# A change to a kernel

A Trainium2 kernel in raw Bass. Each change is traced through the code before it is run; then its result is given, and at the end why.

## The inputs

From the reference program:

~~~python
kernel_name = 'mk_decoder_preln_d1_seqx_r8_217c9c'
~~~

The reference program's inputs, by name, type and shape:

~~~text
x: float32 [64, 128, 128]
ctx_1024: float32 [64, 77, 128]
mask_BxSxS2_if1: int32 [64, 128, 77]
L0_attn_Wq: float32 [128, 128]
L0_attn_Wk: float32 [128, 128]
L0_attn_Wv: float32 [128, 128]
L0_attn_Wff: float32 [128, 128]
L0_attn_bff: float32 [128]
L0_xattn_Wq: float32 [128, 128]
L0_xattn_bq: float32 [128]
L0_xattn_Wk: float32 [128, 128]
L0_xattn_bk: float32 [128]
L0_xattn_Wv: float32 [128, 128]
L0_xattn_bv: float32 [128]
L0_xattn_Wo: float32 [128, 128]
L0_xattn_bo: float32 [128]
L0_ffn_Wp: float32 [128, 128]
L0_ffn_sim_matrix: float32 [8, 128]
L0_ffn_temperature: float32 []
L0_ffn_W1: float32 [8, 128, 512]
L0_ffn_b1: float32 [8, 512]
L0_ffn_W2: float32 [8, 512, 128]
L0_ffn_b2: float32 [8, 128]
~~~

## The kernel

This version passes the check below. Parts that the changes do not touch are left out, as marked.

~~~python
import concourse.bass as bass
from concourse import mybir
from contextlib import ExitStack
from math import exp, prod
F32 = mybir.dt.float32
F32R = mybir.dt.float32r
BF16 = mybir.dt.bfloat16
I32 = mybir.dt.int32
U32 = mybir.dt.uint32
ALU = mybir.AluOpType
ACT = mybir.ActivationFunctionType
AX = mybir.AxisListType
B, S, D = 64, 128, 128
# ... lines 14 to 16 left out
NS = 4
NB = B // NS
T = NS * S
# ... lines 20 to 24 left out
HG = H // NG
GP = 64
KM = GP + KS + 3
# ... lines 28 to 59 left out
STAGES = (7, EARLY_BLOCKS, 13, 15, NB)
WITHIN = (22, 29, 33, 37, NT)
NSTAGE = len(STAGES) - 1
LATE_N = NT - EARLY
PIECES = ((0, 2), (2, 4), (4, 6), (6, 7), (7, 9), (9, 11), (11, 13), (13, 15), (15, 16))
TAIL = 7
ADD_FROM = 24
NX = 4
DEEP_FROM = 8
AHEAD_FROM = EARLY + 1
OUT_AFTER = {29: 0, 31: 1, 33: 2, 35: 3, 37: 4, 38: 5}
# ... lines 71 to 78 stand in the diff
        self.sem, self.per, self.base = sem, per, base
    def val(self, block, k=None):
        return block * self.per + (self.base + (self.per if k is None else k))
def program(nc, x, ctx_in, mask, Wq, Wk, Wv, Wff, bff, xWq, xbq, xWk, xbk, xWv, xbv, xWo, xbo,
            Wp, WpT, sim, temp, W12, out):
    ctx = ExitStack()
    with ctx:
        place_of = {}
        def sb(name, shape, dt=F32):
            tile = ctx.enter_context(nc.sbuf_tensor(name, shape, dt))
            place_of[name] = nc.sbuf_base - prod(shape[1:]) * (2 if dt == BF16 else 4)
# ... lines 90 to 92 left out
        def sem(name, per=1):
# ... lines 94 to 96 left out
        x_v = x.rearrange("(n s) p d -> n p s d", s=NS)
# ... lines 98 to 102 left out
        stk = {n: [dram(f"stk_{n}{i}", [3, D, cols], BF16) for i in range(2)]
               for n, cols in (("q", T), ("k", T), ("cq", T), ("ck", TC))}
# ... lines 105 to 109 left out
        w_q, w_k, w_v, w_ff = (sb(n, [128, 128]) for n in ("w_q", "w_k", "w_v", "w_ff"))
# ... lines 111 to 124 left out
        qkbig = sb("qkbig", [128, 4 * HG * T], BF16)
        cbig = sb("cbig", [128, 2 * H * (TC + T)], BF16)
# ... lines 127 to 130 left out
        xin, xagain = sa("xin", [128, NS, D]), sa("xagain", [128, NS, D])
        cin = sa("cin", [SC, NS, D])
        mk = sa("mk", [SC, NS, S], I32)
        mbT = sa("mbT", [SC, T], BF16)
        xres, x2, x3 = (sa(n, [128, NS, D]) for n in ("xres", "x2", "x3"))
        x2res = pair("x2res", [128, NS, D])
        xn = {n: sa(f"xn_{n}", [128, NS, D]) for n in ("1", "2")}
        xnT = {n: sa(f"xnT_{n}", [128, T]) for n in ("1", "2", "3")}
# ... lines 139 to 144 left out
        parts = {n: sa(f"parts_{n}", [128, 3, T], BF16) for n in ("q", "k", "cq")}
        parts["ck"] = sa("parts_ck", [128, 3, TC], BF16)
        parts["m"] = parts["cm"] = sa("parts_m", [3 * H, T], BF16)
        place = {n: (2, 1, 0) if n in ("k", "ck") else (0, 1, 2) for n in parts}
        rest = {n: sa(f"rest_{n}", [128, T]) for n in ("q", "k")}
        rest["cq"] = rest["q"]
        rest["ck"] = sa("rest_ck", [128, TC])
        def stacks(tile, at, rows, heads, cols):
            return [tile[0:rows, at + i * heads * cols:at + (i + 1) * heads * cols].rearrange("p (h t) -> p h t", h=heads)
                    for i in range(2)]
        qs, ks = stacks(qkbig, 0, KM, HG, T), stacks(qkbig, 2 * HG * T, KM, HG, T)
        cks, cqs = stacks(cbig, 0, CR, H, TC), stacks(cbig, 2 * H * TC, CR, H, T)
# ... lines 157 to 159 left out
        probs = [sa(f"probs{i}", [128, T]) for i in range(4)]
        oT = dict.fromkeys("sc", sa("oT", [128, NO, T]))
        rden = {n: sa(f"rden_{n}", [128, NS, H]) for n in ("s", "c")}
        on = dict.fromkeys("sc", sa("on", [128, NS, H, DH]))
        onT = dict.fromkeys("sc", sa("onT", [128, T]))
# ... lines 165 to 187 left out
        xh, xl = ([over(f"{n}{i}", old) for i, old in enumerate(olds)] for n, olds in (("xh", ("xnT_1", "xin")), ("xl", ("xn_1", "rest_k"))))
# ... lines 189 to 200 left out
        def piece_of(m):
            lo, hi = PIECES[m]
            return slice(4 * lo, 4 * hi), slice(lo * T, hi * T), 4 * (hi - lo)
        const_in = sem("const_in")
# ... lines 205 to 209 left out
        x_in, c_in, mk_in = sem("x_in", 16), sem("c_in", 16), sem("mk_in", 16)
# ... lines 211 to 215 left out
        ln_ok = {n: sem(f"ln{n}_ok", NS) for n in "123"}
        ONE = ("x1T", "x2T", "x3T", "cT", "q", "k", "v", "cq", "ck", "cv", "m", "cm", "onT_s", "onT_c",
               "y_s", "y_c", "pj0", "pj1", "rank")
        filled = {n: sem(f"{n}_filled") for n in ONE}
        drained = {n: sem(f"{n}_drained") for n in ONE}
# ... lines 221 to 224 left out
        part2 = {n: sem(f"{n}_part2") for n in part1}
        part3 = {n: sem(f"{n}_part3") for n in part1}
        split = {n: sem(f"{n}_split", 4) for n in ("m", "cm")}
        dumped = {n: sem(f"{n}_dumped", 16) for n in ("q", "k", "cq", "ck")}
# ... lines 229 to 258 left out
        y12_in = [follow(s, 32) for s in (x_in, xa_in)]
# ... lines 260 to 262 left out
        CONSTS = [(w_q, Wq), (w_k, Wk), (w_v, Wv), (w_ff, Wff), (cw_q, xWq), (cw_k, xWk), (cw_v, xWv), (cw_o, xWo),
# ... lines 264 to 268 left out
        widths = dict(cnt=E, need=E, full=E, seg=32, segs0=32, segs1=32, starts=17, skips=16, over=16, levels=E * 5 + 1,
                      snap=E * NSTAGE, tls=E, ends=E, pre=E, rest_rows=E, base_i=E, cum=E * E,
                      more=E * (B * S // TS), past=EARLY * 16, red=LATE_N, iota2=LATE_N, row_base=LATE_N, tab_f=2 * NT)
        at = {n: sum(list(widths.values())[:k]) for k, n in enumerate(widths)}
        scrap = sb("scrap", [128, sum(widths.values())])
        (cnt, need, full, seg, segs0, segs1, starts, skips, over_n, levels, snap, tls, ends, pre, rest_rows, base_i, cum, more, past,
         red, iota2, row_base, tab_f) = (scrap[:, at[n]:at[n] + w] for n, w in widths.items())
# ... lines 276 to 281 left out
        seg_l, segs0_l, segs1_l = (over(f"{n}_l", "probs3", 0, F32, (128, 512))[:, 64 * k:64 * k + 64]
                                   for k, n in enumerate(("seg", "segs0", "segs1")))
        need_l, starts_l, skips_l = (over(f"{n}_l", "probs3", 0, F32, (128, 512))[:, 192 + 48 * k:240 + 48 * k]
                                     for k, n in enumerate(("need", "starts", "skips")))
        bv_x = scrap[:, 0:128]
        below = sb("below", [128, E, E])
        def out_bank(b, k):
            return 1 - k if b == NB - 1 else k
        def gate_bank(b):
            return 1 if b == NB - 1 else 0
        def gate_of(t):
# ... lines 293 to 300 stand in the diff
            return max((j for j in range(i) if buffer_of(j) == buffer_of(i)), default=None)
        def hi32(ap):
            return ap.bitcast(F32)
        def stage_of(m):
            return STAGES.index(min(b for b in STAGES if b >= PIECES[m][1]))
        def results_of(m, k):
            c, rows, n = piece_of(m)
            return y12_d[k * B * S + rows.start:k * B * S + rows.stop].rearrange("(p c) d -> p c d", c=n)
        def written(engine, m):
            upto = WITHIN[stage_of(m)]
            for k in range(NY):
# ... lines 312 to 315 left out
        def on_(b):
            return not isinstance(b, int) or 0 <= b < NB
        def steps(engine, body, after={}):
# ... lines 319 to 322 left out
        def wait_block(engine, s, b, k=None):
            if on_(b):
                engine.wait_ge(s.sem, s.val(b, k))
# ... lines 326 to 328 left out
        with nc.Block() as block:
            @block.sync
            def _(sp):
                def constants():
                    for dst, src in CONSTS[::2]:
                        sp.dma_start(dst[:], src).then_inc(const_in.sem, 16)
                    sp.wait_ge(ident_ok.sem, 7)
                    for b in range(2):
                        for g in range(NG):
                            ones_under(ks[b], GP * g + KS, slice(0, HG))
                        if b == 0:
                            sp.wait_ge(ln_ok["1"].sem, ln_ok["1"].val(0))
                            sp.dma_start(xin[:], x_v[1]).then_inc(x_in.sem, 16)
# ... lines 342 to 344 left out
                def dump(n, b):
                    sp.wait_ge(part3[n].sem, part3[n].val(b))
                    sp.dma_start(stk[n][b % 2].rearrange("c r t -> r c t"), parts[n][:]).then_inc(dumped[n].sem, 16)
# ... lines 348 to 351 left out
                def stack(n, b, dst):
                    sp.wait_ge(dumped[n].sem, dumped[n].val(b))
# ... lines 354 to 359 left out
                def stack_cross(n, b, dst):
                    sp.wait_ge(dumped[n].sem, dumped[n].val(b))
                    for place, skip in RUNS:
                        left = 3 - skip
                        some = slice(0, left) if n == "cq" else slice(skip, 3)
                        row, view = SC + DH * place, stk[n][b % 2][some].rearrange("c (i g j) t -> g (c i) j t", i=DH, g=NG)
                        for g in range(NG):
                            sp.dma_start(dst[row:row + DH * left, g * HG:(g + 1) * HG, :], view[g]).then_inc(stacked[n].sem, 16)
                def fold(b, dst):
                    sp.wait_ge(drained["m"].sem, drained["m"].val(b))
                    for c in range(3):
# ... lines 371 to 377 stand in the diff
                            if (n, t) != ("ck", 1):
                                stack_cross(n, t - 1, dst[1 - par])
                    if on_(t):
                        wait_block(sp, mb_ok, t - 1)
                        sp.dma_start(mk[:], mask_v[t]).then_inc(mk_in.sem, 16)
                    if on_(t - 3):
                        sp.wait_ge(drained["y_c"].sem, drained["y_c"].val(t - 3))
                        sp.dma_start(x3_v[t - 3], x3[:]).then_inc(x3_st.sem, 16)
                    if on_(t + 2):
                        dump("q", t + 2)
                        dump("k", t + 2)
                    if on_(t):
# ... lines 390 to 398 stand in the diff
                        for n, dst in (("q", qs), ("k", ks)):
                            wait_block(sp, st_f["s"], t)
                            stack(n, t + 2, dst[par])
                    if on_(t + 1):
                        if t + 1 >= FOLDS_ACT:
                            fold(t + 1, qs[1 - par])
                        wait_block(sp, filled["cT"], t)
# ... lines 406 to 411 stand in the diff
                    if t == 0:
                        stack_cross("ck", 0, cks[0])
                    if on_(t):
                        dump("cq", t)
                    if t in BURSTS:
                        for i in range(BURSTS[t][1], BURSTS[t][1] + 2):
                            load(i)
                def load(i):
                    if i == 0:
                        sp.wait_ge(tab_ok.sem, 1)
# ... lines 422 to 499 left out
            def _(pool):
# ... lines 501 to 521 left out
                def power(n, b):
                    pool.wait_ge(ln_st[n].sem, ln_st[n].val(b))
                    wait_block(pool, ln_ok[n], b - 1)
                    nc.gpsimd.tensor_scalar(lnve[n][:], lnmv[n][:, :, 1], LN_EPS, None, ALU.add).then_inc(ln_rs[n].sem, 1)
                    nc.gpsimd.tensor_scalar(lnnm[n][:], lnmv[n][:, :, 0], -1.0, None, ALU.mult).then_inc(ln_rs[n].sem, 1)
                    pool.wait_ge(ln_rs[n].sem, ln_rs[n].val(b, 2))
                    nc.gpsimd.tensor_tensor(out=lnrs[n][:], in0=lnve[n][:], in1=mhalf[:], op=ALU.pow)\
                        .then_inc(ln_rs[n].sem, 1)
                    pool.wait_ge(ln_rs[n].sem, ln_rs[n].val(b))
                    nc.gpsimd.tensor_tensor(out=lnnm[n][:], in0=lnnm[n][:], in1=lnrs[n][:], op=ALU.mult)\
                        .then_inc(ln_nm[n].sem, 1)
# ... lines 533 to 550 left out
                def third(n, b):
                    pool.wait_ge(part2[n].sem, part2[n].val(b))
                    nc.gpsimd.tensor_tensor(out=parts[n][:, place[n][2], :], in0=rest[n][:], in1=parts[n][:, 1, :],
                                            op=ALU.subtract).then_inc(part3[n].sem, 1)
                def twin(b, row):
                    pool.wait_ge(ln_ok["3"].sem, ln_ok["3"].val(b))
                    nc.gpsimd.tensor_copy(row[:, :, 1, 0:D], row[:, :, 0, 0:D]).then_inc(twin_ok.sem, 1)
                    nc.gpsimd.iota(row[:, :, :, D].bitcast(I32), pattern=[[S, NS], [B * S, 2]], base=b * T, channel_multiplier=1)\
# ... lines 559 to 599 left out
                def body(t, par):
# ... lines 601 to 610 left out
                    if on_(t - 1):
                        if t == 1:
                            pool.wait_ge(gate_set.sem, 7)
                        wait_block(pool, drained["y_c"], t - 3)
                        pool.wait_ge(drained["y_s"].sem, drained["y_s"].val(t - 1))
                        residual(x2res[1 - par], x2, bo_b, x2res_ok)
                    if t < NB and on_(t - 4):
                        enlist(t - 4, 1, "s", 6)
                    if on_(t - 3):
                        power("3", t - 3)
                    if t < NB and on_(t - 4):
# ... lines 622 to 642 stand in the diff
                        lo, hi = BURSTS[t]
                        for i in range(lo, hi):
                            rows(t - 4, 4 * (i - lo), 4 * (i - lo) + 4, i)
                        result_rows(t)
                    elif on_(t - 3):
# ... lines 648 to 654 stand in the diff
                    if on_(t):
                        wait_block(pool, mask_ok, t - 1)
                        pool.wait_ge(mk_in.sem, mk_in.val(t))
                        pool.nop(nofuse=True)
                        nc.gpsimd.tensor_scalar(out=mbT[:].rearrange("k (s p) -> k s p", s=NS), in0=mk[:], scalar1=0.0,
# ... lines 660 to 665 stand in the diff
                        .then_inc(preset["ck"].sem, 1)
                def first_places():
                    pool.wait_ge(ident_ok.sem, 9)
                    places(0)
                def numbers():
                    pool.wait_ge(const_in.sem, 16 * len(CONSTS))
                    pool.wait_ge(gate_set.sem, 4)
                    nc.gpsimd.tensor_tensor(out=sim_rn[:], in0=sim_ss[:], in1=mhalf[0:E, 0:1], op=ALU.pow)\
                        .then_inc(iotas.sem, 1)
                    nc.gpsimd.iota(iota_r[:], pattern=[[REGION, E]], base=0, channel_multiplier=0,
                                   allow_small_or_imprecise_dtypes=True).then_inc(iotas.sem, 1)
# ... lines 677 to 707 left out
                for i in range(LATE, NT):
# ... lines 709 to 711 left out
                    if i == 5:
                        rows(NB - 2, 4, 6, i)
                        power("3", NB - 1)
# ... lines 715 to 739 left out
            def _(act):
                for dst, src in CONSTS[1::2]:
                    act.dma_start(dst[:], src).then_inc(const_in.sem, 16)
                def evac(dst, n, b, bank, cols=T, rows=128):
                    act.wait_ge(filled[n].sem, filled[n].val(b))
                    nc.scalar.activation(dst, wb[bank][0:rows, 0:cols], ACT.Copy).then_inc(drained[n].sem, 1)
                def first(n, b, bias=None):
                    p = parts[n]
                    act.wait_ge(filled[n].sem, filled[n].val(b))
                    src = wb[BANK[n]][0:p.shape[0], 0:p.shape[2]]
                    if bias is None:
                        i = nc.scalar.activation(p[:, place[n][0], :], src, ACT.Copy)
                    else:
                        i = nc.scalar.activation(p[:, place[n][0], :], src, ACT.Identity, bias=bias[:, 0:1])
                    i.then_inc(part1[n].sem, 1)
                def fold(b, dst):
                    act.wait_ge(drained["cm"].sem, drained["cm"].val(b))
                    for c in range(3):
                        act.dma_start(dst[CS + c:CS + c + 1, :, :], parts["cm"][H * c:H * (c + 1), :]).then_inc(stacked["cm"].sem, 16)
                def first_folds(b, dst):
                    act.wait_ge(drained["m"].sem, drained["m"].val(b))
                    for c in range(3):
                        for g in range(NG):
                            row, head = GP * g + KS + c, H * c + HG * g
                            act.dma_start(dst[row:row + 1, :, :], parts["m"][head:head + HG, :]).then_inc(stacked["m"].sem, 16)
                def second(n, b):
                    act.wait_ge(drained[n].sem, drained[n].val(b))
                    nc.scalar.activation(parts[n][:, 1, :], rest[n][:], ACT.Copy).then_inc(part2[n].sem, 1)
                def normalise(n, b, src, s):
                    if s == 0:
                        act.wait_ge(ln_nm[n].sem, ln_nm[n].val(b))
                    to = xrow[b % 2][:, s, 0, 0:D] if n == "3" else xn[n][:, s, :]
                    nc.scalar.activation(to, src[:, s, :], ACT.Identity, bias=lnnm[n][:, s:s + 1],
                                         scale=lnrs[n][:, s:s + 1]).then_inc(ln_ok[n].sem, 1)
# ... lines 774 to 780 left out
                            nc.scalar.activation(probs[e % 4][0:rows], sc_a[e % 2][0:rows], ACT.Exp, scale=scale)\
                                .then_inc(exp_ok[n].sem, 1)
                            if e == 11:
                                out_T(n, b, 0)
                        between(u)
                    if on_(b):
                        out_T(n, b, 1)
                def out_T(n, b, k):
                    act.wait_ge(pv_ok[n].sem, pv_ok[n].val(b, 8 * k + 8))
                    nc.scalar.activation(oT[n][:, k, :], pv[k][:], ACT.Copy).then_inc(oT_ok[n].sem, 1)
                def body(t, par):
# ... lines 792 to 800 stand in the diff
                            evac(parts["cm"][:], "cm", t - 2, 0, rows=3 * H)
                        if u == (5 if t < NB else 7) and on_(t - 1):
                            if t == 1:
                                act.wait_ge(preset["cv"].sem, 4)
                            act.wait_ge(filled["cv"].sem, filled["cv"].val(t - 1))
                            nc.scalar.activation(in_pair(cvaug[1 - par])[0:SC, :, :, 0:DH],
                                                 wb[0][0:SC, :].rearrange("p (q g i) -> p q g i", g=NG, i=DH),
                                                 ACT.Copy).then_inc(drained["cv"].sem, 1)
                        if u == 7 and t < NB and on_(t - 2):
# ... lines 810 to 834 stand in the diff
                        if 0 <= u < 0 + NS and on_(t - 3) and t <= NB:
                            norm3(t - 3, u)
                        if u == 4 and on_(t):
                            evac(onT["s"][:], "onT_s", t, 1)
                        if u == gate_of(t)["turned"] and on_(t - 3):
# ... lines 840 to 858 stand in the diff
                            context_queries(t, u - 15)
                        if t in OPENED and u == OPENED[t][1] + 1:
                            high(OPENED[t][0])
                            if t == NB + 1:
                                split_w(LATE)
                    attend("s", t, 128, float(D) ** -0.5, in_x)
                    if t in BURSTS:
                        burst(*BURSTS[t])
                    attend("c", t - 2, SC, float(DH) ** -0.5, in_y)
                    if on_(t) and t > 0:
                        second("cq", t)
# ... lines 870 to 875 stand in the diff
                    if k == 2:
                        first("cq", b, bq_c)
                    if b == 0 and k == 4:
                        second("cq", b)
                def turned(b):
                    evac(xnT["3"][:], "x3T", b, gate_bank(b))
                def squares(b, half):
                    n = f"pj{half}"
                    act.wait_ge(filled[n].sem, filled[n].val(b))
                    for k in range(2):
                        s, a = 2 * half + k, (D + E) * k
# ... lines 887 to 895 left out
                def norm3(b, s):
# ... lines 897 to 900 left out
                    normalise("3", b, x3, s)
# ... lines 902 to 948 left out
                def last_block(i, c):
                    b = NB - 1
                    if (i, c) == (4, 0):
                        evac(onT["c"][:], "onT_c", b, 1)
# ... lines 953 to 971 left out
            def _(dve):
# ... lines 973 to 983 left out
                def stats(n, b, src):
                    wait_block(dve, ln_nm[n], b - 1)
                    for s in range(NS):
                        i = nc.vector.bn_stats(lnst[n][:, s, :], src[:, s, :])
                    i.then_inc(ln_st[n].sem, 1)
                    dve.wait_ge(ln_st[n].sem, ln_st[n].val(b, 1))
                    dve.nop(nofuse=True)
                    for s in range(NS):
                        i = nc.vector.bn_aggr(lnmv[n][:, s, :], lnst[n][:, s, :])
                    i.then_inc(ln_st[n].sem, 1)
                def remainder(n, b, bias=None):
                    p, r = parts[n], rest[n]
                    dve.wait_ge(part1[n].sem, part1[n].val(b))
                    src = wb[BANK[n]][0:p.shape[0], 0:p.shape[2]]
                    if bias is None:
                        i = nc.vector.tensor_tensor(out=r[:], in0=src, in1=p[:, place[n][0], :], op=ALU.subtract)
                    else:
                        i = nc.vector.scalar_tensor_tensor(out=r[:], in0=src, scalar=bias[:, 0:1], in1=p[:, place[n][0], :],
                                                           op0=ALU.add, op1=ALU.subtract)
                    i.then_inc(drained[n].sem, 1)
# ... lines 1004 to 1060 left out
                def weigh(b):
# ... lines 1062 to 1064 left out
                    dve.wait_ge(ln_ok["3"].sem, ln_ok["3"].val(b))
# ... lines 1066 to 1089 left out
                def masks(b, dst, k):
# ... lines 1091 to 1095 left out
                    nc.vector.tensor_copy(dst[0:SC, k * n:(k + 1) * n, :], mbT[:].unsqueeze(1).broadcast_to([SC, n, T]))\
                        .then_inc(mask_ok.sem, 1)
                def body(t, par):
                    def in_x(u):
                        if u < NO and on_(t - 3):
                            divide("c", t - 3, u)
                        if u in MASKS and on_(t - 1):
                            masks(t - 1, cqs[1 - par], MASKS.index(u))
                        if u == 6 and on_(t - 3):
                            wait_block(dve, x3_st, t - 4)
                            add_residual("c", t - 3, x2res[1 - par], x3)
# ... lines 1107 to 1121 stand in the diff
                        if u < NO and on_(t):
                            divide("s", t, u)
                        if u == 6 and on_(t):
                            wait_block(dve, x2res_ok, t - 1)
# ... lines 1126 to 1132 stand in the diff
                            choose(t - 3)
                        if u == gate_of(t)["mark"] and on_(t - 3):
                            mark(t - 3)
                        if u == gate_of(t)["weigh"] and on_(t - 3):
                            weigh(t - 3)
                        if u == gate_of(t)["route"] and on_(t - 3):
                            route(t - 3)
                        if u == 18 and on_(t) and t > 0:
                            wait_block(dve, part3["q"], t + 2)
                            remainder("cq", t, bq_c)
                        if t - 3 == EARLY_BLOCKS - 1 and u == 17:
# ... lines 1144 to 1152 left out
                            split_both(LATE)
                        if t == NB + 1 and u == 17:
                            divide("c", NB - 1, 0)
                        if u == 3 and t in BURSTS:
                            result(BURSTS[t][1] - 1)
                    def in_x_too(u):
                        in_x(u)
                        if t - 3 == EARLY_BLOCKS and 0 < u < 10:
                            early_table(u)
                        if u == 2 and t in BURSTS:
                            split_both(BURSTS[t][0])
# ... lines 1164 to 1169 stand in the diff
                    maxima("cm", t - 1, SC, in_y)
                def low(i):
                    dve.wait_ge(xh_ok.sem, xh_ok.val(i))
                    nc.vector.tensor_tensor(out=xl[i % 2], in0=x_bank[:], in1=hi32(xh[i % 2]), op=ALU.subtract)\
                        .then_inc(xl_ok.sem, 1)
                def split_w(i):
                    dve.wait_ge(w_in[i % NW].sem, w_in[i % NW].val(i // NW))
                    if i >= NY:
                        dve.wait_ge(yT_ok.sem, yT_ok.val(i - NY))
                    nc.vector.tensor_copy(bias[i % NY][:], wraw[i % NW][:, F + FC * D:F + FC * D + FC + 1]).then_inc(bias_ok.sem, 1)
                    dve.wait_ge(wh_ok.sem, wh_ok.val(i))
# ... lines 1181 to 1190 left out
                def split_both(i):
                    if i == 0:
                        dve.wait_ge(dumped["cq"].sem, dumped["cq"].val(NB - 1))
# ... lines 1194 to 1266 left out
                def steps_between(out, first):
                    n = out.shape[1]
                    step(nc.vector.tensor_tensor(out=out, in0=first[:, 1:n + 1], in1=first[:, 0:n], op=ALU.subtract))
# ... lines 1270 to 1409 left out
                def gate():
                    dve.wait_ge(const_in.sem, 16 * len(CONSTS))
# ... lines 1412 to 1439 left out
                def last_block(i, c):
# ... lines 1441 to 1446 left out
                    if (i, c) == (4, 3):
                        stats("3", b, x3)
# ... lines 1449 to 1471 left out
            def _(pe):
# ... lines 1473 to 1479 left out
                def transposes(n, b, bank, pieces, rows):
                    claim(bank, n, b)
                    for j, src in enumerate(pieces):
                        w = src.shape[0]
                        i = nc.tensor.transpose(wb[bank][0:rows, j * w:(j + 1) * w], src, ident[0:w, 0:w])
                    i.then_inc(filled[n].sem, 1)
                def product(n, b, lhsT, rhs, cols):
                    claim(BANK[n], n, b)
                    nc.tensor.matmul(wb[BANK[n]][:, 0:cols], lhsT, rhs, start=True, stop=True).then_inc(filled[n].sem, 1)
# ... lines 1489 to 1527 left out
                    i.then_inc(pv_ok[n].sem, 1)
                def beside(attn, maxi, between):
                    for u in range(STEPS):
                        if maxi and u < UNITS:
                            scores(maxi[0], maxi[1], u, *maxi[2:])
                        if attn:
                            n, b, qst, kst, va, cols, last = attn
                            if LEAD <= u < UNITS + LEAD:
                                shifted(n, b, u - LEAD, qst, kst, cols)
                            if u >= LEAD + 2 and u % 2 == 0:
                                values(n, b, u - LEAD - 3, va, last)
# ... lines 1539 to 1544 stand in the diff
                        transposes("x2T", b, 1, [xn["2"][:, s, :] for s in range(NS)], 128)
                    if k == 2:
                        pe.wait_ge(drained["x2T"].sem, drained["x2T"].val(b))
                        product("cq", b, cw_q[:], xnT["2"][:], T)
                def maxima_T(n, b):
                    claim(BANK[n], n, b)
                    pe.wait_ge(split[n].sem, split[n].val(b))
                    for s in range(NS):
                        i = nc.tensor.matmul(wb[BANK[n]][0:3 * H, s * S:(s + 1) * S],
                                             third_m[:, s].rearrange("p c h -> p (c h)"), identb[:], start=True, stop=True)
                    i.then_inc(filled[n].sem, 1)
# ... lines 1556 to 1570 left out
                def body(t, par):
                    def in_x(u):
                        if u < NO and on_(t - 3):
                            outputs_T("c", t - 3, u)
                        if u == 3 and on_(t - 3):
                            divided_T("c", t - 3)
                        if u == 4 and t >= NB and on_(t - 2):
                            maxima_T("cm", t - 2)
                        if u == (4 if t < NB else 6) and on_(t - 1):
                            by_token("cv", t - 1, 0, cT, cw_v[:], D, SC)
                        if u == 5 and on_(t - 3):
                            project("c", t - 3, cw_o)
                        if u == 6 and t < NB and on_(t - 2):
# ... lines 1584 to 1605 stand in the diff
                        if u == 3 and on_(t):
                            divided_T("s", t)
                        if u == gate_of(t)["turn"] and on_(t - 3):
                            turn3(t - 3)
                        if u == 5 and on_(t):
                            project("s", t, w_ff)
                        if u == 6 and on_(t + 1) and t >= FOLDS_ACT - 1:
# ... lines 1613 to 1620 stand in the diff
                            count_before(t - 3)
                        if t in OPENED and u == OPENED[t][1]:
                            front(OPENED[t][0])
                        if t == NB + 1 and u == 16:
                            outputs_T("c", NB - 1, 0)
                        if u == 2 and t in BURSTS:
                            back(BURSTS[t][1] - 1)
                    if t == -1:
                        for u in range(STEPS):
                            in_x(u)
                    attn = maxi = None
                    wait_block(pe, max_ok["cm"], t - 2)
                    if on_(t):
                        pe.wait_ge(drained["v"].sem, drained["v"].val(t))
                        pe.wait_ge(stacked["m"].sem, stacked["m"].val(t))
                        attn = ("s", t, qs[par], ks[par], vaug[par], S, ("c", t - 3))
                    if on_(t + 1):
# ... lines 1638 to 1641 left out
                        maxi = ("m", t + 1, qs[1 - par], ks[1 - par], S)
# ... lines 1643 to 1651 left out
                    if on_(t + 1) and t < FOLDS_ACT - 1:
# ... lines 1653 to 1676 left out
                def turn3(b):
                    pe.wait_ge(ln_ok["3"].sem, ln_ok["3"].val(b))
                    transposes("x3T", b, gate_bank(b), [xrow[b % 2][:, s, 0, 0:D] for s in range(NS)], 128)
                def gate_scores(b, half):
# ... lines 1681 to 1683 left out
                    for k in range(2):
                        s = 2 * half + k
                        i = nc.tensor.matmul(wb[half][:, (D + E) * k:(D + E) * (k + 1)], xnT["3"][:, s * S:(s + 1) * S],
# ... lines 1687 to 1732 left out
                def rest(i, c):
# ... lines 1734 to 1737 left out
                def tile(i, before, behind, between=None):
# ... lines 1739 to 1743 left out
                    if before is not None:
                        down(before, 2)
                        rest(before, 2)
# ... lines 1747 to 1749 left out
                    if before is not None:
                        down(before, 3)
                        rest(before, 3)
# ... lines 1753 to 1761 left out
                    rest(i, 0)
# ... lines 1763 to 1765 left out
                    rest(i, 1)
                def last_half(i):
                    for c in (2, 3):
                        down(i, c)
                        rest(i, c)
# ... lines 1771 to 1797 left out
def kernel(x, ctx_1024, mask_BxSxS2_if1, L0_attn_Wq, L0_attn_Wk, L0_attn_Wv, L0_attn_Wff, L0_attn_bff, L0_xattn_Wq,
# ... lines 1799 to 1810 left out
    arrays = {
        "x": a(x), "ctx": a(ctx_1024), "mask": a(mask_BxSxS2_if1).transpose(0, 2, 1),
        "Wq": a(L0_attn_Wq).T[:, by_place], "Wk": a(L0_attn_Wk).T[:, by_place], "Wv": a(L0_attn_Wv).T[:, by_slot],
        "Wff": a(L0_attn_Wff).T[by_slot], "bff": a(L0_attn_bff),
        "xWq": a(L0_xattn_Wq).T[:, by_place], "xbq": a(L0_xattn_bq)[by_place],
        "xWk": a(L0_xattn_Wk).T[:, by_place], "xbk": a(L0_xattn_bk)[by_place],
        "xWv": a(L0_xattn_Wv).T[:, by_slot], "xbv": a(L0_xattn_bv)[by_slot], "xWo": a(L0_xattn_Wo).T[by_slot], "xbo": a(L0_xattn_bo),
        "Wp": a(L0_ffn_Wp), "WpT": a(L0_ffn_Wp).T, "sim": a(L0_ffn_sim_matrix),
# ... lines 1819 to 1831 left out
~~~

## The check

Each version is built for the chip and then run in the instruction-level simulator with its race detector on. The run must end, and the outputs must be finite and agree with the reference within bounds. A version can fail by a data race, a semaphore race, a deadlock, NaN or inf, wrong values, a read of memory that it has not written, or a refusal by the build. The simulator fills memory that was never written with NaN and refuses most reads of bytes that still belong to an earlier tile.

## Change 1, to the kernel above

~~~diff
--- before.py
+++ after.py
@@ -71,8 +71,9 @@
 GATE = dict(turn=4, turned=5, scores=(8, 9), squares=(8, 9), choose=12, mark=13, odds=14, count=15, weigh=15, route=16)
 LAST_GATE = dict(turn=0, turned=1, scores=(2, 5), squares=(3, 6), choose=9, mark=10, odds=11, count=11, weigh=12, route=12)
 SELF = dict(turn=8, q=10, k=13)
-FIRST_SELF = dict(turn=5, q=7, k=10)
+CROSS_SELF = dict(turn=4, q=6, k=9)
 FOLDS_ACT = 3
+NONE = -9
 OPENED = {NB - 1: (0, 17), NB: (2, 17), NB + 1: (4, 13)}
 class Steps:
     def __init__(self, sem, per, base=0):
@@ -293,8 +294,14 @@
             return LAST_GATE if t == NB + 1 else GATE
         def buffer_of(i):
             return i % 2 if i < DEEP_FROM else i % NX
-        def self_of(t):
-            return FIRST_SELF if t == 0 else SELF
+        def v_step(t):
+            return 2 if t in (-1, 0) else 12
+        def self_block(t, cross):
+            if cross:
+                return t + 3 if t in (-1, 0) else NONE
+            return NONE if t in (0, 1) else t + 2
+        def self_steps(cross):
+            return CROSS_SELF if cross else SELF
         def of_tiles(i):
             return buffer_of(i), sum(buffer_of(j) == buffer_of(i) for j in range(i))
         def before_in_buffer(i):
@@ -371,7 +378,12 @@
                         for g in range(NG):
                             row, head = GP * g + KS + c, H * c + HG * g
                             sp.dma_start(dst[row:row + 1, :, :], parts["m"][head:head + HG, :]).then_inc(stacked["m"].sem, 16)
+                def next_input(b):
+                    wait_block(sp, ln_ok["1"], b - 1)
+                    sp.dma_start(xin[:], x_v[b]).then_inc(x_in.sem, 16)
                 def body(t, par):
+                    if t == -1:
+                        next_input(2)
                     if on_(t - 1):
                         for n, dst in (("ck", cks), ("cq", cqs)):
                             wait_block(sp, st_f["c"], t - 3)
@@ -390,9 +402,8 @@
                         wait_block(sp, stacked["ck"], t - 1)
                         sp.nop(nofuse=True)
                         dump("ck", t)
-                    if on_(t + 3) and t + 3 != 1:
-                        wait_block(sp, ln_ok["1"], t + 2)
-                        sp.dma_start(xin[:], x_v[t + 3]).then_inc(x_in.sem, 16)
+                    if on_(t + 3) and t + 3 not in (1, 2, 3):
+                        next_input(t + 3)
                     if on_(t + 2):
                         if t + 2 == 1:
                             sp.wait_ge(max_f["m"].sem, max_f["m"].val(0, 1))
@@ -406,6 +417,9 @@
                         sp.dma_start(cin[:], ctx_v[t + 1]).then_inc(c_in.sem, 16)
                         wait_block(sp, xres_ok, t)
                         sp.dma_start(xagain[:], x_v[t + 1]).then_inc(xa_in.sem, 16)
+                        if t == -1:
+                            fold(0, qs[0])
+                            next_input(3)
                     if t == NB - 1:
                         load(0)
                         load(1)
@@ -622,21 +636,29 @@
                         enlist(t - 4, 2, "s", 11)
                     if t == 1:
                         third("cq", 0)
-                    if on_(t + 2):
+                    if on_(self_block(t, False)):
                         third("q", t + 2)
+                    if t == 0:
+                        power("1", 3)
                     if on_(t):
                         third("ck", t)
-                    if on_(t + 2):
-                        pool.wait_ge(drained["k"].sem, drained["k"].val(t + 2))
-                        nc.gpsimd.tensor_copy(parts["k"][:, 1, :], rest["k"][:]).then_inc(part2["k"].sem, 1)
-                        third("k", t + 2)
+                    if on_(self_block(t, False)):
+                        keys(t + 2)
+                    if t == -1:
+                        power("1", 2)
                     if on_(t + 1):
                         shares("m", t + 1)
+                    if on_(self_block(t, True)):
+                        third("q", t + 3)
+                    if t == -1:
+                        keys(2)
                     if t < NB and on_(t - 4):
                         enlist(t - 4, 3, "c", 2)
                         enlist(t - 4, 4, "c", 5)
                     if on_(t):
                         power("2", t)
+                    if t == 0:
+                        keys(3)
                     if t < NB and on_(t - 4):
                         enlist(t - 4, 5, "c", 9)
                     if t in BURSTS:
@@ -648,7 +670,7 @@
                         norms(t - 3)
                     if t < NB and on_(t - 4):
                         enlist(t - 4, 6, "c", 12)
-                    if on_(t + 3):
+                    if on_(t + 3) and t not in (-1, 0):
                         power("1", t + 3)
                     if t < NB and on_(t - 4):
                         enlist(t - 4, 7, "c", 15)
@@ -660,6 +682,10 @@
                                                 scalar2=MASKED, op0=ALU.is_equal, op1=ALU.mult).then_inc(mb_ok.sem, 1)
                         if t > 0:
                             third("cq", t)
+                def keys(b):
+                    pool.wait_ge(drained["k"].sem, drained["k"].val(b))
+                    nc.gpsimd.tensor_copy(parts["k"][:, 1, :], rest["k"][:]).then_inc(part2["k"].sem, 1)
+                    third("k", b)
                 def places(i):
                     nc.gpsimd.tensor_copy(cks[i][0:SC].rearrange("p h (s k) -> p (h s) k", k=SC),
                                           identb[0:SC, 0:SC].unsqueeze(1).broadcast_to([SC, H * NS, SC]))\
@@ -792,9 +818,10 @@
                     def in_x(u):
                         if t == 1:
                             context_queries(0, u - 1)
-                        at = 0 if t == 0 else 2
-                        if at <= u < at + NS and on_(t + 2):
-                            normalise("1", t + 2, xin, u - at)
+                        if 2 <= u < 2 + NS and on_(self_block(t, False)):
+                            normalise("1", t + 2, xin, u - 2)
+                        if t == 0 and 10 <= u < 10 + NS:
+                            normalise("1", 3, xin, u - 10)
                         if u == 4 and on_(t - 3):
                             evac(onT["c"][:], "onT_c", t - 3, 1)
                         if u == 5 and t >= NB and on_(t - 2):
@@ -810,25 +837,14 @@
                             evac(parts["cm"][:], "cm", t - 2, 0, rows=3 * H)
                         if u == (8 if t < NB else 6) and on_(t - 2):
                             fold(t - 2, cqs[par])
-                        if u == self_of(t)["turn"] and on_(t + 2):
-                            evac(xnT["1"][:], "x1T", t + 2, 0)
                         if u == 9 and on_(t):
                             evac(cT[:], "cT", t, 1, TC)
                         if u == 10 and t == -2:
                             act.wait_ge(const_in.sem, 16 * len(CONSTS))
-                        if u == self_of(t)["q"] and on_(t + 2):
-                            if t + 2 >= 1:
-                                act.wait_ge(dumped["q"].sem, dumped["q"].val(t + 1))
-                            first("q", t + 2)
+                        projections(self_block(t, False), False, u)
                         if u == 11 and on_(t):
                             wait_block(act, dumped["ck"], t - 1)
                             first("ck", t, bk_c)
-                        if u == self_of(t)["q"] + 2 and on_(t + 2):
-                            second("q", t + 2)
-                        if u == self_of(t)["k"] and on_(t + 2):
-                            if t + 2 >= 1:
-                                act.wait_ge(dumped["k"].sem, dumped["k"].val(t + 1))
-                            first("k", t + 2)
                         if u == 13 and on_(t):
                             second("ck", t)
                     def in_y(u):
@@ -840,19 +856,23 @@
                             turned(t - 3)
                         if u == (7 if t >= FOLDS_ACT - 1 else 0) and on_(t + 1):
                             evac(parts["m"][:], "m", t + 1, 0, rows=3 * H)
-                        if u == 0 and on_(t + 1) and t + 1 < FOLDS_ACT:
+                        if u == 0 and 0 < t + 1 < FOLDS_ACT:
                             first_folds(t + 1, qs[1 - par])
+                        if t == -1 and u == 1:
+                            for s in range(NS):
+                                normalise("1", 2, xin, s)
                         if u in gate_of(t)["squares"] and on_(t - 3):
                             squares(t - 3, gate_of(t)["squares"].index(u))
                         if 10 <= u < 10 + NS and on_(t):
                             normalise("2", t, x2, u - 10)
-                        if u == 13 and on_(t + 2):
+                        if u == v_step(t) + 1 and on_(t + 2):
                             if t + 2 == 0:
                                 act.wait_ge(preset["v"].sem, 4)
                             act.wait_ge(filled["v"].sem, filled["v"].val(t + 2))
                             nc.scalar.activation(in_pair(vaug[par])[:, :, :, 0:DH],
                                                  wb[0][:].rearrange("p (q g i) -> p q g i", g=NG, i=DH),
                                                  ACT.Copy).then_inc(drained["v"].sem, 1)
+                        projections(self_block(t, True), True, u)
                         if u == gate_of(t)["odds"] and on_(t - 3):
                             odds(t - 3)
                         if on_(t) and t > 0:
@@ -870,6 +890,20 @@
                     if t in BURSTS or t + 1 in BURSTS:
                         if t <= NB:
                             split_w(OPENED[t][0])
+                def projections(b, cross, u):
+                    at = self_steps(cross)
+                    if u == at["turn"] and on_(b):
+                        evac(xnT["1"][:], "x1T", b, 0)
+                    if u == at["q"] and on_(b):
+                        if b >= 1:
+                            act.wait_ge(dumped["q"].sem, dumped["q"].val(b - 1))
+                        first("q", b)
+                    if u == at["q"] + 2 and on_(b):
+                        second("q", b)
+                    if u == at["k"] and on_(b):
+                        if b >= 1:
+                            act.wait_ge(dumped["k"].sem, dumped["k"].val(b - 1))
+                        first("k", b)
                 def context_queries(b, k):
                     if k == 0:
                         evac(xnT["2"][:], "x2T", b, 1)
@@ -1107,15 +1141,18 @@
                         if u == 7 and on_(t - 3):
                             stats("3", t - 3, x3)
                         if t == 1 and u == 4:
-                            wait_block(dve, part3["q"], 2)
+                            wait_block(dve, part3["q"], 3)
                             remainder("cq", 0, bq_c)
-                        if u == self_of(t)["q"] + 1 and on_(t + 2):
+                        if t == 0 and u == 3:
+                            dve.wait_ge(x_in.sem, x_in.val(3))
+                            stats("1", 3, xin)
+                        if u == SELF["q"] + 1 and on_(self_block(t, False)):
                             wait_block(dve, part3["cq"], t - 1)
                             remainder("q", t + 2)
                         if u == 12 and on_(t):
                             wait_block(dve, part3["ck"], t - 1)
                             remainder("ck", t, bk_c)
-                        if u == self_of(t)["k"] + 1 and on_(t + 2):
+                        if u == SELF["k"] + 1 and on_(self_block(t, False)):
                             wait_block(dve, part3["k"], t + 1)
                             remainder("k", t + 2)
                     def in_y(u):
@@ -1126,7 +1163,12 @@
                             add_residual("s", t, xres, x2)
                         if u == 7 and on_(t):
                             stats("2", t, x2)
-                        if u == 10 and on_(t + 3):
+                        if u == CROSS_SELF["q"] + 1 and on_(self_block(t, True)):
+                            remainder("q", t + 3)
+                        if u == CROSS_SELF["k"] + 1 and on_(self_block(t, True)):
+                            wait_block(dve, part3["k"], t + 2)
+                            remainder("k", t + 3)
+                        if u == 10 and on_(t + 3) and t not in (-1, 0):
                             dve.wait_ge(x_in.sem, x_in.val(t + 3))
                             stats("1", t + 3, xin)
                         if u == gate_of(t)["choose"] and on_(t - 3):
@@ -1164,6 +1206,8 @@
                     if t == -1:
                         for u in range(STEPS):
                             in_x(u)
+                        dve.wait_ge(x_in.sem, x_in.val(2))
+                        stats("1", 2, xin)
                     maxima("m", t + 1, S, in_x_too if t != -1 else None)
                     if t in BURSTS:
                         burst(*BURSTS[t])
@@ -1539,6 +1583,18 @@
                                 values(n, b, u - LEAD - 2, va, last)
                         if between is not None:
                             between(u)
+                def projections(b, cross, u):
+                    at = self_steps(cross)
+                    if u == at["turn"] and on_(b):
+                        pe.wait_ge(ln_ok["1"].sem, ln_ok["1"].val(b))
+                        transposes("x1T", b, 0, [xn["1"][:, s, :] for s in range(NS)], 128)
+                    if u == at["q"] and on_(b):
+                        pe.wait_ge(drained["x1T"].sem, drained["x1T"].val(b))
+                        if b == 0:
+                            pe.wait_ge(const_in.sem, 16 * len(CONSTS))
+                        product("q", b, w_q[:], xnT["1"][:], T)
+                    if u == at["k"] and on_(b):
+                        product("k", b, w_k[:], xnT["1"][:], T)
                 def context_queries(b, k):
                     if k == 0:
                         pe.wait_ge(ln_ok["2"].sem, ln_ok["2"].val(b))
@@ -1584,22 +1640,13 @@
                             maxima_T("cm", t - 2)
                         if t == 1:
                             context_queries(0, u)
-                        if u == self_of(t)["turn"] and on_(t + 2):
-                            pe.wait_ge(ln_ok["1"].sem, ln_ok["1"].val(t + 2))
-                            transposes("x1T", t + 2, 0, [xn["1"][:, s, :] for s in range(NS)], 128)
                         if u == 9 and on_(t):
                             pe.wait_ge(c_in.sem, c_in.val(t))
                             transposes("cT", t, 1, [cin[:, s, :] for s in range(NS)], 128)
-                        if u == self_of(t)["q"] and on_(t + 2):
-                            pe.wait_ge(drained["x1T"].sem, drained["x1T"].val(t + 2))
-                            if t == -2:
-                                pe.wait_ge(const_in.sem, 16 * len(CONSTS))
-                            product("q", t + 2, w_q[:], xnT["1"][:], T)
                         if u == 11 and on_(t):
                             pe.wait_ge(drained["cT"].sem, drained["cT"].val(t))
                             product("ck", t, cw_k[:], cT[:], TC)
-                        if u == self_of(t)["k"] and on_(t + 2):
-                            product("k", t + 2, w_k[:], xnT["1"][:], T)
+                        projections(self_block(t, False), False, u)
                     def in_y(u):
                         if u < NO and on_(t):
                             outputs_T("s", t, u)
@@ -1613,8 +1660,9 @@
                             maxima_T("m", t + 1)
                         if u in gate_of(t)["scores"] and on_(t - 3):
                             gate_scores(t - 3, gate_of(t)["scores"].index(u))
-                        if u == 12 and on_(t + 2):
+                        if u == v_step(t) and on_(t + 2):
                             by_token("v", t + 2, 0, xnT["1"], w_v[:], D, S)
+                        projections(self_block(t, True), True, u)
                         if on_(t) and t > 0:
                             context_queries(t, u - 14)
                         if u == gate_of(t)["count"] and on_(t - 3):
~~~

### Trace

1. The diff, hunk by hunk.
 - Constants: `FIRST_SELF` goes, `CROSS_SELF` (4, 6, 9) and `NONE = -9` come. Helpers `v_step`, `self_block`, `self_steps` are added.
 - SP: `next_input`. x block 2 loads at the start of body(-1). `fold(0, qs[0])` and block 3 come at its end. Loads are dropped for t+3 in (1, 2, 3). Touches `xin`, `x_in`, `stacked["m"]`.
 - Pool: `keys`, `power("1", ...)` and `third("q", ...)` are regrouped for t=-1 and 0.
 - ACT: normalise of 2 moves to in_y u=1 at t=-1, and of 3 to in_x u=10..13 at t=0. `first_folds` loses block 0. V evacuates at `v_step + 1`. `projections` is added.
 - DVE: stats of 2 follow in_x of t=-1, and stats of 3 sit at t=0 u=3. Remainders move, and `cq` 0 waits `part3["q"]` 3.
 - PE: the same regrouping, with V at `v_step`.

2. Coverage. `self_block(t, False)` gives t=-2→0, -1→1, 0→NONE, 1→NONE, 2→4, 13→15. `self_block(t, True)` gives -1→2, 0→3, otherwise NONE. `on_(-9)` is false. Blocks 0..15 appear once each, in order, on every engine. Stats: 1 at t=-2, then 2, 3, then 4 at t=1. Powers: 1 (t=-2), 2, 3, 4 (t=1). Normalises: 0, 1, 2, 3, then 4 at t=2. The semaphore counts stay monotone with one increment group per block.

3. `xin`. Load 2 waits `ln_ok["1"]` of 1, so ACT has read block 1, whose statistics preceded `ln_nm`. Load 3 waits `ln_ok` of 2. Load 4, in body(1), waits `ln_ok` of 3, done at t=0 u=13. No two loads are in flight together, so `x_in` cannot be met by mixed increments. DVE waits `x_in.val(2)` and `x_in.val(3)` before the stats, and ACT is reached through `ln_st` → pool → `ln_nm`.

4. Does normalise 2 overwrite `xn_1` under the transposes of 1? ACT already waited `filled["x1T"]` of 1 in `evac` at t=-1, in_x u=8. For block 3, the evac of 2 at in_y u=4 came first. `lnnm` and `lnrs` are rewritten by `power`, which waits `ln_ok` of b-1. `stats` waits `ln_nm` of b-1 before touching `lnst` and `lnmv`.

5. `xnT["1"]`. At t=-1, V of 1 is issued at in_y u=2 and ACT waits `filled["v"]` of 1 at u=3. Only at u=4 does it write `x1T` 2. At t=0, V of 2 reads at u=2 and x1T 3 is written at u=4 after that wait. At t=1, `v_step(1)` is 12 and no self projection runs, so V of 3 finds block 3. Block 4 comes at t=2, in_x u=8. Each V product gets its own block.

6. `vaug[par]` at t=0 receives block 2 at u=3 instead of u=13, while attention of block 0 used `vaug[0]`. All `values("s", 0, ...)` belong to the in_x half, ahead of the V product on PE. The Trainium skill (TensorE page) states that MATMULs start and complete in program order, so `filled["v"]` of 2 follows those reads.

7. PSUM banks. At t=-1 the in_y order on bank 0 is m(0), v(1), x1T(2), then q and k on `BANK`. ACT drains m at u=0, v at u=3, x1T at u=4; DVE drains q at u=7 and k at u=10. The fills stand at u=2, 4, 6 and 9, so each `claim` meets a drain that sits earlier or at the same step. At t=0 y_s enters at u=5 and DVE drains it at u=6, before its q remainder at u=7. `onT_s` is evacuated before `projections` in u=4. No order inversion arises. The body of `claim` is left out.

8. `rest["q"]`, shared with `cq`. Remainder q(2) has no wait on part3; but `first("q", 2)` waits `dumped["q"]` of 1, whose dump waits `part3` of 1, so pool has finished reading. q(3) follows the same way from dumped 2. cq(0) at t=1 waits `part3["q"]` of 3. Formerly q(3) at t=1 waited `part3["cq"]` of 0 and so separated cq(0) from cq(1). That link is gone: is cq(1), at in_y u=18 waiting only `part3["q"]` of 3, free to overwrite `rest_q` while `third("cq", 0)` reads?

9. `part1["cq"]` of 1 needs `filled["cq"]` of 1, from PE at in_y u=16 of t=1. That half of t=1 carries the maxima "cm" of block 0, whose scores read `cqs[0]`. Those rows come from `stack_cross("cq", 0, ...)`, which waits `dumped["cq"]` of 0, which waits `part3["cq"]` of 0. DVE too runs `maxima("cm", 0, ...)` with in_y inside it. The PE wait on `stacked["cq"]` lies among left-out lines, but the scores need it in any version. The same chain protects `parts["cq"]`. The suspicion does not lead to a race.

10. q(4) at t=2 waits `part3["cq"]` of 1, and k(4) waits `part3["k"]` of 3. k(2) and k(3) wait on 1 and 2. `first("k")` waits dumped b-1, which also guards the pool copy into `parts["k"][:, 1, :]`.

11. DRAM `stk`. Dump q(2) writes slot 0, which stack q(0) read. Its source is q(2) from PE's in_y of t=-1, after the maxima of block 0, whose scores needed stacked q(0) and k(0). For q(3) the maxima of block 1 do the same at t=0.

12. `fold(0, qs[0])`. At t=-1 par is 1, so `qs[1 - par]` was `qs[0]`: same target and the same 3·NG DMAs of 16. It waits `drained["m"]` of 0. ACT's folds of 1 need m(1), evacuated after PE passed `stacked["m"].val(0)` at the start of t=0, so increments from the two queues do not mix. The same wait orders the rewrite of `parts_m`.

13. Cycle hunt, t=-1. SP next_input(2) needs ACT in_x u=5, which needs power 1 from t=-2. DVE needs x_in 2 after in_x, then serves m(0). Pool: third q(1), keys(1), power 2, shares m(0), third q(2), keys(2). ACT: m(0), normalise 2, V, x1T, q (dumped 1, already reached by SP), k. SP: dumps of 1, the stacks after `max_f` of m(0), cin and xagain, fold(0) after m(0), load 3 after normalise 2. Every edge points backwards.

14. t=0. DVE u=3 needs load 3, which needs normalise 2 only. Pool power 3 then precedes third ck and shares m(1). ACT u=10 needs power 3. In in_y, third q(3) needs ACT u=8, and power 2 of block 0 needs DVE u=7; ACT u=10 then follows. keys(3) needs DVE u=10. `first("q", 3)` needs dump q(2), early in body(0) and fed by pool at t=-1. No cycle appears. The pool lines 601 to 610 are left out.

15. At t=1, third cq(0) needs ACT u=5 and DVE u=4, while SP sits at dump cq(0). Nothing in in_x of t=1 needs a later SP step. No new operand form appears: the instructions are the same ones moved, with no new allocation.

16. Weighing. No fault was found. The riskiest new access is the overwrite of `rest_q` by cq(1) after the separating q(3) remainder moved away; `sp.wait_ge(dumped[n].sem, dumped[n].val(b))` in `stack_cross`, feeding the cm scores of block 0, closes it. The remaining risk lies in left-out waits. The version is expected to pass.

Verdict before the run: it passes the check (chance of passing: 82 in 100).

### Result

The version passed the check. It also gave the right result on a Trainium2 chip.

## Why change 1 passed

A near version deadlocked:

~~~text
DeadlockException: Deadlock detected!
simulate(): machine quiescent with 50 timeline(s) still parked — deadlock:
  core 0 I-13051: parked on SemWait { wait: SyncWait { sync_type: semaphore, id: 201, ant_name: Some("exp_s_ok"), wait_mode: sem_ge_imm, wait_value: Some(11), wait_reg: None }, receive_overhead_ns: 29 }
  core 0 I-172: parked on SemWait { wait: SyncWait { sync_type: semaphore, id: 182, ant_name: Some("ck_part3"), wait_mode: sem_ge_imm, wait_value: Some(1), wait_reg: None 
~~~

From that version to this one:

~~~diff
--- before.py
+++ after.py
@@ -639,10 +639,12 @@
                     if on_(self_block(t, False)):
                         third("q", t + 2)
+                    if t == 0:
+                        power("1", 3)
                     if on_(t):
                         third("ck", t)
                     if on_(self_block(t, False)):
                         keys(t + 2)
-                    if t in (-1, 0):
-                        power("1", t + 3)
+                    if t == -1:
+                        power("1", 2)
                     if on_(t + 1):
                         shares("m", t + 1)
~~~

The tightest place is Pool's order at t=0. ACT gained `if t == 0 and 10 <= u < 10 + NS: normalise("1", 3, xin, u - 10)`, and its first call waits `ln_nm["1"]` of block 3, which `power("1", 3)` raises. In ACT's program, `first("ck", t, bk_c)` stands at u=11 and `second("ck", t)` at u=13, both behind u=10. Pool's `third("ck", 0)` waits `part2["ck"]`, raised by that second call. `power("1", 3)` must therefore precede `third("ck", t)`, and the lines `if t == 0: power("1", 3)` put it there. Its input is ready: DVE runs `stats("1", 3, xin)` at u=3.

The near version ran `power("1", t + 3)` after `third("ck", t)`. At t=0 this closes a cycle: Pool in `third("ck", 0)`, ACT at u=10 before `second("ck", 0)`. The message fits. The wait for `ck_part3` to reach 1 is likely SP's `dump("ck", 0)`, and the wait for `exp_s_ok` to reach 11 is likely PE starved of exponentials from the stopped ACT. At t=-1 `third("ck", ...)` does not run, so `power("1", 2)` could stay put. The rule comes from the code: each engine's program is in order, and `normalise`, `third` and `power` carry blocking waits. The result confirms the cycle is gone.

The trace in hindsight. The forecast was right. Step 14 decided it: it notes that power 3 precedes `third("ck", ...)` and that ACT u=10 needs power 3. It stops short of saying that ACT reaches `second("ck", 0)` only at u=13, so the reverse order would deadlock. Step 16 named the `rest_q` overwrite as riskiest, while the near version's run points to Pool's order. 

Step 7 rested on the unseen `claim` and `BANK`, step 9 on PE's unseen wait on `stacked["cq"]`, and step 14 on unseen Pool lines. The simulator pass with its race detector settles these for the simulated run: no race on `rest_q` and no cycle. The right result on the chip is a separate observation.

To carry over. When an instruction with a wait is moved earlier in one engine's program, list what that engine issues after it, and check that the engine producing the awaited value does not first wait for any of those.
